# A change to a kernel

A Trainium2 kernel in raw Bass. Each change is traced through the code before it is run; then its result is given, and at the end why.

## The inputs

From the reference program:

~~~python
kernel_name = 'mk_adj_preln_d2_adj_r2_81eb5b'
_drawn_inputs = setup_inputs
def setup_inputs(seed: int=0):
    np.random.seed(seed)
    _w = jnp.asarray
    def _rec_inputs():
        import jax
        import jax.numpy as jnp
        _gk = jax.random.key(seed)
        x = -0.0005207 + 1.001 * jax.random.normal(jax.random.fold_in(_gk, 1), (8192, 128), jnp.float32)
        _w = (1.0 + jnp.arange(8192, dtype=jnp.float32)) ** (-0.5)
        _w = _w / _w.mean()
        _pij = jnp.clip(0.000488281 * _w[:, None] * _w[None, :], 0.0, 1.0)
        _a = jax.random.uniform(jax.random.fold_in(_gk, 2), (8192, 8192)) < _pij
        adj = _a.astype(jnp.int32)
        return (x, adj)
    x, adj = _rec_inputs()
    def _L0_gnn_setup():
        import jax, jax.numpy as jnp
        import numpy as np
        N = 4096
        D_IN = 128
        D_OUT = 128
        NEG_INF = -9000000000000000.0
        key = jax.random.key(seed)
        k1, k2, k3, k4 = jax.random.split(key, 4)
        node_features = jax.random.normal(k1, (N, D_IN), dtype=jnp.float32)
        adjacency_matrix = jax.random.randint(k2, (N, N), 0, 2, dtype=jnp.int32)
        W = jax.random.normal(k3, (D_OUT, D_IN), dtype=jnp.float32) / np.sqrt(D_IN)
        b_W = jnp.zeros((D_OUT,), dtype=jnp.float32)
        a_vec = jax.random.normal(k4, (2 * D_OUT,), dtype=jnp.float32) / np.sqrt(2 * D_OUT)
        b_a = jnp.zeros((1,), dtype=jnp.float32)
        return {'node_features': node_features, 'adjacency_matrix': adjacency_matrix, 'W': W, 'b_W': b_W, 'a_vec': a_vec, 'b_a': b_a}
    _L0_gnn_all = _L0_gnn_setup()
    _L0_gnn_in = {k: v for k, v in _L0_gnn_all.items() if k in ('W', 'b_W', 'a_vec', 'b_a')}
    del _L0_gnn_all
    def _L1_gnn_setup():
        import jax, jax.numpy as jnp
        import numpy as np
        N, F_IN, F_OUT = (4096, 128, 128)
        ALPHA = 0.2
        NEG = -9000000000000000.0
        key = jax.random.key(seed)
        k1, k2, k3, k4, k5 = jax.random.split(key, 5)
        h = jax.random.normal(k1, (N, F_IN), dtype=jnp.float32)
        adj = jax.random.randint(k2, (N, N), 0, 2, dtype=jnp.int32)
        W_w = jax.random.normal(k3, (F_IN, F_OUT), dtype=jnp.float32) / np.sqrt(F_IN)
        W_b = jax.random.normal(k4, (F_OUT,), dtype=jnp.float32) * 0.01
        a = jax.random.normal(k5, (2 * F_OUT, 1), dtype=jnp.float32) / np.sqrt(2 * F_OUT)
        return {'h': h, 'adj': adj, 'W_w': W_w, 'W_b': W_b, 'a': a}
    _L1_gnn_all = _L1_gnn_setup()
    _L1_gnn_in = {k: v for k, v in _L1_gnn_all.items() if k in ('W_w', 'W_b', 'a')}
    del _L1_gnn_all
    return {'x': x, 'adj': adj, 'L0_gnn_W': _L0_gnn_in['W'], 'L0_gnn_b_W': _L0_gnn_in['b_W'], 'L0_gnn_a_vec': _L0_gnn_in['a_vec'], 'L0_gnn_b_a': _L0_gnn_in['b_a'], 'L1_gnn_W_w': _L1_gnn_in['W_w'], 'L1_gnn_W_b': _L1_gnn_in['W_b'], 'L1_gnn_a': _L1_gnn_in['a']}
def setup_inputs(seed=0):
    import zlib
    import numpy as np
    out = dict(_drawn_inputs(seed))
    spreads = {'L0_gnn_b_W': (0.0, 0.1)}
    factors = {'L1_gnn_W_b': 6.954}
    for name, (base, spread) in spreads.items():
        noise = np.random.default_rng([zlib.crc32(name.encode()), seed]).standard_normal(out[name].shape)
        drawn = base * np.exp(spread * noise) if base else spread * noise
        out[name] = jnp.asarray(drawn.astype(out[name].dtype))
    for name, factor in factors.items():
        out[name] = (out[name] * factor).astype(out[name].dtype)
    return out
~~~

## The kernel

This version passes the check below. Parts that the changes do not touch are left out, as marked.

~~~python
import concourse.bass as bass
from concourse import mybir
from contextlib import ExitStack
import math
NODES = 8192
DIM = 128
LAYERS = 2
EPS = 1e-5
TILE = 128
TILES = NODES // TILE
QUADS = 4
QROWS = 32
SPAN = NODES // QUADS
RGROUPS = TILE // QROWS
BYTES = 4
BLOCKS = SPAN // (QROWS * BYTES)
CHUNKS = BLOCKS * BYTES
# ... lines 18 to 21 left out
ROW = 2 * PART
KAPPA = 4.0
LEAK = 0.2
NO_EDGE = 9e15
MAX_T, MAX_S, MAX_W, MAX_B, MIN_W = 4.0, 32.0, 1.0, 128.0, 2.0 ** -6
LIMITS = [MAX_W, MAX_B, MAX_S, MAX_T]
EDGE_WORD = 0x20202020
LOW_Z_WORD = [0x10101010, 0x02020202]
SHIFT_G1 = [0, 3]
SHIFT_G2 = [1, 4]
# ... lines 32 to 37 stand in the diff
class Tile:
    def __init__(self, k, u=None, step=2):
        self.k, self.u, self.step = k, u, step
        self.p, self.p4 = k % 2, k % 4
        self.t = k if u is None else step * u + k
        self.n = k // 2 if u is None else step // 2 * u + k // 2
        self.n4 = k // 4 if u is None else u + k // 4
    def plus(self, d):
        return Tile(self.k + d, self.u, self.step)
    @property
    def exists(self):
        return self.u is not None or 0 <= self.k < TILES
# ... lines 50 to 60 stand in the diff
        body(Tile(k))
def gat_kernel(nc, x, adj, w_0, b_w_0, a_vec_0, b_a_0, w_1, b_w_1, a_1, out):
    F32, F16, I8, I32, U32, FP8 = (mybir.dt.float32, mybir.dt.float16, mybir.dt.int8, mybir.dt.int32,
                                   mybir.dt.uint32, mybir.dt.float8e4)
    ALU, ACT, AX = mybir.AluOpType, mybir.ActivationFunctionType, mybir.AxisListType
    ds = bass.ds
    mask_dram = nc.dram_tensor("mask_bytes", (TILES // 2, 128, NODES), I8, kind="Internal").ap()
    rows_dram = [nc.dram_tensor(f"node_rows_{l}", (TILES, TILE, 2 * ROW), F16, kind="Internal").ap() for l in range(LAYERS)]
    st_dram = [nc.dram_tensor(f"neg_s_and_t_{l}", (2, NODES), F32, kind="Internal").ap() for l in range(LAYERS)]
    x1_dram = nc.dram_tensor("x_after_layer_0", (NODES, DIM), F32, kind="Internal").ap()
    with ExitStack() as ctx:
        def sb(name, shape, dt):
            return ctx.enter_context(nc.sbuf_tensor(name, shape, dt))
        def ps(name):
            return ctx.enter_context(nc.psum_tensor(name, [128, 512], F32))
        def sem(name):
            return ctx.enter_context(nc.semaphore(name))
        adj_sb = sb("adj_sb", [128, RGROUPS, SPAN], I32)
        sign_a = sb("sign_a", [128, 2, NODES], I8)
        sign_z = sb("sign_z", [128, 2, NODES], I8)
        pair_a = sb("pair_a", [128, NODES], I8)
# ... lines 82 to 92 stand in the diff
        h_sum = sb("h_sum", [128, DIM], F32)
        h_mean = sb("h_mean", [128, DIM], F32)
        part_a = sb("part_a", [128, 2, ROW], F32)
        part_ac = sb("part_ac", [128, 2, ROW], F32)
        joined = sb("joined", [128, 2, PART], F32)
        empty = sb("empty", [128, 2, 1], F32)
        den = sb("den", [128, 2, 1], F32)
        rden = sb("rden", [128, 2, 1], F32)
# ... lines 101 to 112 left out
        ident = sb("ident", [128, 128], F32)
# ... lines 114 to 121 left out
        id_and_a = [sb(f"id_and_a_{l}", [128, EXT], F32) for l in range(LAYERS)]
        w_ext = [sb(f"w_ext_{l}", [128, EXT], F32) for l in range(LAYERS)]
        bias = [sb(f"bias_{l}", [128, EXT], F32) for l in range(LAYERS)]
        n_limits = len(LIMITS)
        largest = sb("largest", [128, LAYERS * n_limits], F32)
        limit_row = sb("limit_row", [128, LAYERS * n_limits], F32)
        broken = sb("broken", [128, LAYERS * (n_limits + 1)], F32)
        verdict = sb("verdict", [128, 2], F32)
# ... lines 130 to 138 stand in the diff
        cast_done = sem("cast_done")
        packed, pair_stored, pair_loaded = sem("packed"), sem("pair_stored"), sem("pair_loaded")
        class LayerSems:
            def __init__(self, l):
                self.zsign_act, self.zsign_dve = sem(f"zsign_act_{l}"), sem(f"zsign_dve_{l}")
                self.edge_bits, self.turned = sem(f"edge_bits_{l}"), sem(f"turned_{l}")
                self.g1_ready, self.g_ready = sem(f"g1_ready_{l}"), sem(f"g_ready_{l}")
                self.tile_summed = sem(f"tile_summed_{l}")
                self.part_a, self.part_ac, self.fin = sem(f"part_a_{l}"), sem(f"part_ac_{l}"), sem(f"fin_{l}")
                self.x_old = [sem(f"x_old_{l}_{p}") for p in range(2)]
                self.x_stored = [sem(f"x_stored_{l}_{p}") for p in range(2)]
                self.stats, self.mean_var = sem(f"stats_{l}"), sem(f"mean_var_{l}")
                self.centred, self.var_eps, self.rstd = sem(f"centred_{l}"), sem(f"var_eps_{l}"), sem(f"rstd_{l}")
                self.turned_ps, self.centred_t = sem(f"turned_ps_{l}"), sem(f"centred_t_{l}")
                self.h_raw, self.ext = sem(f"h_raw_{l}"), sem(f"ext_{l}")
                self.h_sum, self.h_mean, self.st_kept = sem(f"h_sum_{l}"), sem(f"h_mean_{l}"), sem(f"st_kept_{l}")
# ... lines 155 to 162 stand in the diff
        broken_known, broken_counted, path_known = sem("broken_known"), sem("broken_counted"), sem("path_known")
        limits = sem("limits")
        x_src = [x, x1_dram]
        x_dst = [x1_dram, out]
        def row_slot(l, T):
            return (T.p4, T.n4) if l == 0 else (T.p, T.n)
        FIN = 6
        def x_of(l, T):
# ... lines 171 to 174 left out
        def _(sp):
            def load_adj(T, r):
                for a in range(QUADS):
                    sp.nop(nofuse=True)
                    sp.dma_start(adj_sb[QROWS * a:QROWS * (a + 1), r, :],
                                 adj[ds(T.t * TILE + QROWS * r, QROWS), SPAN * a:SPAN * (a + 1)]) \
                      .then_inc(adj_loaded[r], 16)
            def load_x_old(l, T):
                if T.u is not None or T.k >= 2:
                    sp.wait_ge(S[l].fin, FIN * (T.t - 1))
                sp.nop(nofuse=True)
                sp.dma_start(x_old[:, T.p, :], x_src[l][ds(T.t * TILE, TILE), :]).then_inc(S[l].x_old[T.p], 16)
            def store_x_new(l, T):
                sp.wait_ge(S[l].fin, FIN * (T.t + 1))
                sp.nop(nofuse=True)
                sp.dma_start(x_dst[l][ds(T.t * TILE, TILE), :], x_new[:, T.p, :]).then_inc(S[l].x_stored[T.p], 16)
            def store_rows(l, T):
                sp.wait_ge(S[l].low, T.t + 1)
                sp.nop(nofuse=True)
# ... lines 194 to 212 stand in the diff
                sp.dma_start(dst.rearrange("p (b k) r -> p b (k r)", k=BYTES),
                             src.rearrange("b (j k) r -> j b (k r)", k=BYTES)).then_inc(S[l].rows_loaded[g], 16)
# ... lines 215 to 221 stand in the diff
                sp.dma_start(a_raw[1][:], a_1.rearrange("(c p) o -> p (c o)", p=DIM)).then_inc(weights_loaded, 16)
                sp.dma_start(b_raw[0][:], b_w_0.rearrange("(p o) -> p o", o=1)).then_inc(weights_loaded, 16)
                sp.dma_start(b_raw[1][:], b_w_1.rearrange("(p o) -> p o", o=1)).then_inc(weights_loaded, 16)
                sp.dma_start(b_a_sb[:], b_a_0.partition_broadcast(128)).then_inc(weights_loaded, 16)
            for g in range(1, TILES // first):
                sp.dma_start(x_all[:, first * g:first * (g + 1), :], x_tiles[:, first * g:first * (g + 1), :]).then_inc(x_rest, 16)
            for r in range(RGROUPS):
                load_adj(Tile(0), r)
            def load_quadrant(a):
                for p in range(4):
                    sp.wait_ge(S[0].rows_stored[p], 16 * BLOCKS // 4 * (a + 1))
                for g in range(VGROUPS):
                    load_rows(0, a, g)
            for a in range(QUADS):
                for k in range(BLOCKS * a, BLOCKS * a + NODE_STEP):
                    store_rows(0, Tile(k))
                if a:
                    load_quadrant(a - 1)
# ... lines 240 to 246 stand in the diff
            def store_pair(T):
                sp.wait_ge(packed, T.t + 1)
                sp.nop(nofuse=True)
                sp.dma_start(mask_dram[ds(T.n, 1), :, :].rearrange("o p c -> p (o c)"), pair_a[:]).then_inc(pair_stored, 16)
            def load_pair(T):
                T.wait_before(sp, S[1].edge_bits, 1)
                sp.nop(nofuse=True)
                sp.dma_start(pair_a[:], mask_dram[ds(T.n, 1), :, :].rearrange("o p c -> p (o c)")).then_inc(pair_loaded, 16)
            def layer_0_tile(T):
                if T.plus(1).exists:
                    for r in range(RGROUPS):
                        sp.wait_ge(cast_done, RGROUPS * T.t + r + 1)
# ... lines 259 to 266 left out
            sweep(sp, layer_0_tile)
            load_x_old(0, Tile(TILES - 1))
            def reload_rows(g):
                for a in range(QUADS):
                    if (a, g) != (QUADS - 1, VGROUPS - 1):
# ... lines 272 to 280 left out
            store_pair(Tile(TILES - 1))
            sp.wait_ge(pair_stored, 16 * TILES // 2)
            load_pair(Tile(0))
            for g in range(1, VGROUPS - 1):
                sp.wait_ge(rows_free, g + 1)
                reload_rows(g)
            sp.wait_ge(S[0].tile_summed, TILES)
            reload_rows(VGROUPS - 1)
# ... lines 289 to 295 stand in the diff
            for p in range(2):
                sp.wait_ge(S[0].x_stored[p], 16 * TILES // 2)
            load_x_old(1, Tile(0))
            load_x_old(1, Tile(1))
            def layer_1_tile(T):
                if T.p == 1 and T.plus(1).exists:
                    load_pair(T.plus(1))
                if T.plus(-2).exists:
                    store_x_new(1, T.plus(-2))
                    load_x_old(1, T)
            for k in range(HEAD):
                layer_1_tile(Tile(k))
            with sp.Fori(HEAD // 2, TAIL // 2) as u:
# ... lines 309 to 313 left out
            store_x_new(1, Tile(TILES - 1))
            for p in range(2):
                sp.wait_ge(S[1].x_stored[p], 16 * TILES // 2)
        @block.gpsimd
        def _(pool):
            pool.memset(minus_half[:], -0.5).then_inc(ident_ready, 1)
            pool.memset(averager[:], 1.0 / NODES).then_inc(ident_ready, 1)
            pool.memset(ident[:], 0.0).then_inc(ident_ready, 1)
# ... lines 322 to 327 stand in the diff
                T.wait_before(pool, S[l].ext, 2)
                pool.nop(nofuse=True)
                pool.tensor_tensor(rstd[:, T.p, :], var_eps[:, T.p, :], minus_half[:], ALU.pow).then_inc(S[l].rstd, 1)
            def node_rest(l, T):
                pool.wait_ge(S[l].ext, T.t + 1)
                if T.u is None and T.k == 0:
                    if l:
                        pool.wait_ge(S[0].h_mean, 1)
# ... lines 336 to 346 left out
                if T.u is not None or used:
                    pool.wait_ge(S[l].rows_stored[slot], 16 * used)
                pool.nop(nofuse=True)
                pool.tensor_scalar(row_parts[:, slot, ROW:ROW + PART], ext[:, T.p, 0:PART], b_and_d[:, T.p, 1:2], 1.0,
                                   ALU.mult, ALU.mult).then_inc(S[l].high_d, 1)
            for l in range(LAYERS):
                if l:
                    pool.wait_ge(S[0].nat_ps, 1)
# ... lines 355 to 360 stand in the diff
                    if rest.exists:
                        node_rest(l, rest)
                sweep(pool, body, trail=1 - l, step=[NODE_STEP, 2][l])
        @block.tensor
        def _(pe):
            pe.wait_ge(weights_loaded, 7 * 16)
            pe.wait_ge(ident_ready, 4)
            for l in range(LAYERS):
                pe.transpose(ps_t[l][:, 0:128], w_raw[l][:], ident[:]).then_inc(setup_pe, 1)
            pe.wait_ge(setup_dve, LAYERS)
            w_oi = [w_raw[0], w_tr[1]]
            for l in range(LAYERS):
                pe.matmul(ps_h[:, 8 * l:8 * l + 5], w_oi[l][:], id_and_a[l][:, DIM:EXT], start=True, stop=True) \
                  .then_inc(setup_pe, 1)
                pe.matmul(acc[0][l][:, 0:EXT], b_wide[l][:], id_and_a[l][:], start=True, stop=True).then_inc(setup_pe, 1)
            pe.wait_ge(setup_dve, LAYERS + 1)
            def turn(l, T):
                pe.wait_ge(S[l].centred, T.t + 1)
                T.wait_before(pe, S[l].centred_t, 2)
                pe.transpose(ps_t[T.p][:, 0:DIM], centred[:, T.p, :], ident[:]).then_inc(S[l].turned_ps, 1)
            def project(l, T):
                pe.wait_ge(S[l].centred_t, T.t + 1)
                T.wait_before(pe, S[l].ext, 1)
                pe.matmul(ps_h[:, 0:EXT], centred_t[:, T.p, :], w_ext[l][:], start=True, stop=True).then_inc(S[l].h_raw, 1)
            def close_nodes(l):
# ... lines 386 to 391 stand in the diff
                if T.u is None and T.k == 0:
                    turn(0, T)
                    turn(0, T.plus(1))
                project(0, T)
                if T.plus(2).exists:
                    turn(0, T.plus(2))
            sweep(pe, first_nodes, step=NODE_STEP)
            close_nodes(0)
            turn_at, project_at = 8, 24
            for l in range(LAYERS):
                def tile(T):
                    pe.wait_ge(S[l].g_ready, T.t + 1)
                    T.wait_before(pe, S[l].part_a, 2)
                    T.wait_before(pe, S[l].part_ac, 2)
                    pe.nop(nofuse=True)
                    stationary = [m[:, T.p, :].bitcast(FP8).rearrange("p (b i k) -> p b k i", b=BLOCKS, k=BYTES)
                                  for m in (g1, g2)]
                    for c in range(CHUNKS):
                        if T.u is None and T.k == 0 and c % (CHUNKS // VGROUPS) == 0:
                            pe.wait_ge(S[l].rows_loaded[c // (CHUNKS // VGROUPS)], 16 * QUADS)
                        for s in range(2):
                            mm = pe.matmul(acc[T.p][s][:, 0:ROW], stationary[s][:, c // BYTES, c % BYTES, :],
                                           node_rows[:, c, ROW * s:ROW * (s + 1)],
                                           start=(c == 0), stop=(c == CHUNKS - 1), skip_group_check=True)
                        if l == 0 and T.u is None and T.k == TILES - 1 and c % (CHUNKS // VGROUPS) == CHUNKS // VGROUPS - 1 \
                                and c < CHUNKS - 1:
                            mm.then_inc(rows_free, 1)
                        if l == 0 and T.plus(-2).exists:
                            if c == turn_at:
                                turn(1, T.plus(-2))
                            if c == project_at:
                                project(1, T.plus(-2))
                    mm.then_inc(S[l].tile_summed, 1)
                if l == 1:
                    pe.wait_ge(broken_known, 1)
                    pe.matmul(ps_mean[:, DIM:DIM + LAYERS * (n_limits + 1)], averager[:], broken[:], start=True, stop=True) \
                      .then_inc(broken_counted, 1)
# ... lines 429 to 434 stand in the diff
                        turn(1, Tile(k))
                        project(1, Tile(k))
                    close_nodes(1)
        @block.scalar
        def _(act):
            def node_copy(l, T):
                act.wait_ge(S[l].turned_ps, T.t + 1)
                T.wait_before(act, S[l].h_raw, 2)
                nc.scalar.copy(centred_t[:, T.p, :], ps_t[T.p][:, 0:DIM]).then_inc(S[l].centred_t, 1)
            def node_high(l, T):
# ... lines 445 to 449 left out
                if T.u is not None or used:
# ... lines 451 to 458 left out
            def cast(T, r):
                if r == 0 and (T.u is not None or T.k >= 2):
                    act.wait_ge(S[0].edge_bits, T.t - 1)
                    act.wait_ge(packed, T.t - 1)
                act.wait_ge(adj_loaded[r], 16 * QUADS * (T.t + 1))
                nc.scalar.activation(sign_a[:, T.p, SPAN * r:SPAN * (r + 1)], adj_sb[:, r, :], ACT.Sign, scale=-1.0) \
                  .then_inc(cast_done, 1)
            def z_sign(l, T, r):
                if r == 0:
                    T.wait_before(act, S[l].turned, 2)
                nc.scalar.activation(sign_z[:, T.p, SPAN * r:SPAN * (r + 1)], t_row[:], ACT.Sign, scale=-1.0,
                                     bias=neg_s[:, ds(RGROUPS * T.t + r, 1)]).then_inc(S[l].zsign_act, 1)
            def part_one(l, T):
                act.wait_ge(S[l].tile_summed, T.t + 1)
# ... lines 473 to 478 stand in the diff
                    act.wait_ge(S[l - 1].part_ac, TILES)
                    act.wait_ge(S[l - 1].part_a, TILES)
                nc.scalar.activation(coef_a[:], nat[:, 0:TILES], ACT.Exp, scale=-1.0).then_inc(S[l].coefs, 1)
                nc.scalar.activation(coef_c[:], nat[:, 0:TILES], ACT.Exp, scale=-LEAK).then_inc(S[l].coefs, 1)
            def first_nodes(T):
                if T.u is None and T.k == 0:
                    node_copy(0, T)
                if T.plus(1).exists:
                    node_copy(0, T.plus(1))
                node_high(0, T)
                if T.u is None and T.k >= TILES - RGROUPS:
                    cast(Tile(0), T.k - (TILES - RGROUPS))
            sweep(act, first_nodes, step=NODE_STEP)
# ... lines 492 to 499 stand in the diff
            cast(Tile(1), 2)
            cast(Tile(1), 3)
            for r in range(2):
                z_sign(0, Tile(1), r)
            def layer_0_tile(T):
                before, done, ahead = T.plus(-2), T.plus(-1), T.plus(2)
                if done.exists:
# ... lines 507 to 511 left out
                if ahead.exists:
                    z_sign(0, ahead, 0)
                    cast(ahead, 1)
                    z_sign(0, ahead, 1)
                    cast(ahead, 2)
                if before.exists:
                    node_high(1, before)
                if ahead.exists:
# ... lines 520 to 527 stand in the diff
                for r in range(2):
                    z_sign(1, Tile(k), r)
            def layer_1_tile(T):
                if T.plus(-1).exists:
                    part_one(1, T.plus(-1))
                if T.plus(2).exists:
                    for r in range(2):
                        z_sign(1, T.plus(2), r)
            sweep(act, layer_1_tile, trail=1)
        @block.vector
        def _(dve):
# ... lines 539 to 564 left out
            dve.wait_ge(weights_loaded, 7 * 16)
            dve.wait_ge(ident_ready, 4)
            steps = sem("setup_steps")
# ... lines 568 to 573 left out
            for l in range(LAYERS):
                ia = id_and_a[l]
                step(nc.vector.tensor_copy(ia[:, 0:DIM], ident[:]))
# ... lines 577 to 581 left out
                step(nc.vector.tensor_scalar(b_wide[l][:], ident[:], 0.0, b_raw[l][:, 0:1], ALU.mult, ALU.add))
            settle()
            for l in range(LAYERS):
                dve.wait_ge(setup_pe, l + 1)
                nc.vector.tensor_copy(w_tr[l][:], ps_t[l][:, 0:128]).then_inc(setup_dve, 1)
# ... lines 587 to 590 left out
            for l in range(LAYERS):
                step(nc.vector.tensor_copy(w_ext[l][:, DIM:EXT], ps_h[:, 8 * l:8 * l + 5]))
                step(nc.vector.tensor_copy(bias[l][:], acc[0][l][:, 0:EXT]))
# ... lines 594 to 620 left out
            def z_sign(l, T, r):
                if T.u is None and T.k < 2 and l:
                    dve.wait_ge(S[l - 1].turned, TILES)
                T.wait_before(dve, S[l].turned, 2)
                nc.vector.tensor_scalar(sign_z[:, T.p, SPAN * r:SPAN * (r + 1)], t_row[:],
                                        neg_s[:, ds(RGROUPS * T.t + r, 1)], -1.0, ALU.is_gt, ALU.mult) \
                  .then_inc(S[l].zsign_dve, 1)
            def mask_bits(l, T):
                if l == 0:
                    dve.wait_ge(cast_done, RGROUPS * (T.t + 1))
# ... lines 631 to 634 left out
                dve.wait_ge(S[l].zsign_act, 2 * (T.t + 1))
                dve.wait_ge(S[l].zsign_dve, 2 * (T.t + 1))
                bits = sign_z[:, T.p, :].bitcast(U32)
                nc.vector.scalar_tensor_tensor(out=bits, in0=bits, scalar=LOW_Z_WORD[T.p], in1=edges,
                                               op0=ALU.bitwise_xor, op1=ALU.bitwise_and).then_inc(S[l].edge_bits, 1)
            def pack(T):
                edges, pair = sign_a[:, T.p, :].bitcast(U32), pair_a[:].bitcast(U32)
                if T.p == 0:
                    if T.u is not None or T.k:
# ... lines 644 to 649 left out
            def turn_bits(l, T):
                dve.wait_ge(S[l].edge_bits, T.t + 1)
                if T.u is None and T.k < 2 and l:
                    dve.wait_ge(S[l - 1].tile_summed, TILES)
                T.wait_before(dve, S[l].tile_summed, 2)
                nc.vector.transpose(g2[:, T.p, :].bitcast(U32).rearrange("p (b r i) -> p r b i", r=RGROUPS, i=QROWS),
                                    sign_z[:, T.p, :].bitcast(U32).rearrange("p (r b i) -> p r b i", r=RGROUPS, i=QROWS)) \
                  .then_inc(S[l].turned, 1)
            def split_g1(l, T):
                dve.wait_ge(S[l].turned, T.t + 1)
# ... lines 660 to 667 left out
            def finish_weigh(l, T):
                dve.wait_ge(S[l].part_a, T.t + 1)
                dve.wait_ge(S[l].tile_summed, T.t + 1)
                nc.vector.scalar_tensor_tensor(out=part_ac[:, T.p, :], in0=acc[T.p][1][:, 0:ROW], scalar=coef_c[:, ds(T.t, 1)],
                                               in1=part_a[:, T.p, :], op0=ALU.mult, op1=ALU.add).then_inc(S[l].part_ac, 1)
            def finish_join(l, T):
                dve.wait_ge(S[l].part_ac, T.t + 1)
                nc.vector.tensor_tensor(joined[:, T.p, :], part_ac[:, T.p, 0:PART], part_ac[:, T.p, PART:ROW], ALU.add) \
# ... lines 676 to 689 left out
            def finish_add(l, T):
                dve.wait_ge(S[l].fin, FIN * T.t + 5)
                dve.wait_ge(S[l].x_old[T.p], 16 * (T.n + 1))
                if T.u is not None or T.k >= 2:
# ... lines 694 to 703 left out
                ins.then_inc(limits, 1)
                dve.wait_ge(limits, n_limit_steps[0])
            def keep_largest(l, k, values):
                limit_step(nc.vector.tensor_reduce(largest[:, n_limits * l + k:n_limits * l + k + 1], values, AX.X, ALU.max,
                                                   apply_absolute_value=True))
            def measure_layer(l):
                keep_largest(l, 0, w_ext[l][:, 0:DIM])
# ... lines 711 to 717 stand in the diff
                    limit_step(nc.vector.tensor_scalar(broken[:, LAYERS * n_limits + l:LAYERS * n_limits + l + 1],
# ... lines 719 to 724 stand in the diff
                limit_step(nc.vector.tensor_reduce(verdict[:, 1:2], counts[:, LAYERS * n_limits:], AX.X, ALU.max))
                limit_step(nc.vector.tensor_scalar(verdict[:, 0:1], verdict[:, 0:1], 0.0, None, ALU.is_gt))
# ... lines 727 to 754 stand in the diff
                if behind.exists:
                    node_low(0, behind, 0)
                if ahead.exists:
                    node_mean(0, ahead)
                if behind.exists:
                    node_low(0, behind, 1)
# ... lines 761 to 767 stand in the diff
            for l in range(LAYERS):
                open_layer(l)
                def tile(T):
                    ahead, done, before = T.plus(1), T.plus(-1), T.plus(-2)
                    done_nodes, before_nodes = l == 0 and done.exists, l == 0 and before.exists
                    if ahead.exists:
                        z_sign(l, ahead, 2)
                    if done.exists:
# ... lines 776 to 788 left out
                    if ahead.exists:
                        if l == 0 and T.u is None and T.k < 1:
# ... lines 791 to 802 left out
                    if done_nodes:
                        node_stats(1, done)
                    if before_nodes:
                        node_low(1, before, 0)
                    if done_nodes:
                        node_mean(1, done)
                    if before_nodes:
                        node_low(1, before, 1)
# ... lines 811 to 816 stand in the diff
        h_all = wide[:, 0:NODES].rearrange("p (t d) -> p t d", d=DIM)
        score = wide[:, NODES:2 * NODES]
        t_wide = masks[:].rearrange("p m s c -> p (m s c)").bitcast(F32)
        adj_rows = adj_sb[:].rearrange("p r c -> p (r c)")
        limit = adj_rows.bitcast(F32)
        row_max, row_sum, row_scale = den[:, 0, :], empty[:, 0, :], rden[:, 0, :]
        scalar_of = nat[:, 0:TILES]
        class GeneralSems:
            def __init__(self, l):
                self.x_loaded, self.x_normal, self.scaled = sem(f"gx_loaded_{l}"), sem(f"gx_normal_{l}"), sem(f"gx_scaled_{l}")
                self.node_steps, self.turned, self.copied = sem(f"gnode_steps_{l}"), sem(f"gturned_{l}"), sem(f"gcopied_{l}")
                self.projected, self.node_done = sem(f"gprojected_{l}"), sem(f"gnode_done_{l}")
                self.nat_turned, self.nat_copied = sem(f"gnat_turned_{l}"), sem(f"gnat_copied_{l}")
                self.st_stored, self.t_loaded = sem(f"gst_stored_{l}"), sem(f"gt_loaded_{l}")
                self.rows_loaded, self.row_steps = sem(f"grows_loaded_{l}"), sem(f"grow_steps_{l}")
                self.shifted, self.exp_done = sem(f"gshifted_{l}"), sem(f"gexp_done_{l}")
                self.p_turned, self.p_copied, self.p_used = sem(f"gp_turned_{l}"), sem(f"gp_copied_{l}"), sem(f"gp_used_{l}")
                self.x_done, self.x_stored = sem(f"gx_done_{l}"), sem(f"gx_stored_{l}")
        G = [GeneralSems(l) for l in range(LAYERS)]
        general_block = ctx.enter_context(nc.Block())
        def in_order(eng, counter, base, steps):
            done = [0]
            def step(ins):
# ... lines 840 to 842 left out
                eng.wait_ge(counter, base + done[0])
                eng.nop(nofuse=True)
            return step
        @general_block.sync
        def _(sp):
            with sp.If(sp.value_load(use_general[0:1, 0:1]) > 0):
                for l in range(LAYERS):
                    g = G[l]
                    with sp.Fori(0, TILES) as t:
                        sp.dma_start(x_old[:, 0, :], x_src[l][ds(t * TILE, TILE), :]).then_inc(g.x_loaded, 16)
# ... lines 853 to 855 left out
                    sp.dma_start(st_dram[l].rearrange("c (t m) -> (c t) m", m=TILE), nat_t[:]).then_inc(g.st_stored, 16)
                    sp.wait_ge(g.st_stored, 16)
                    sp.dma_start(t_wide, st_dram[l][1, :].partition_broadcast(128)).then_inc(g.t_loaded, 16)
                    with sp.Fori(0, TILES) as t:
                        sp.dma_start(adj_rows, adj[ds(t * TILE, TILE), :]).then_inc(g.rows_loaded, 16)
                        sp.dma_start(x_old[:, 0, :], x_src[l][ds(t * TILE, TILE), :]).then_inc(g.rows_loaded, 16)
                        sp.wait_ge(g.x_done, t + 1)
                        sp.nop(nofuse=True)
                        sp.dma_start(x_dst[l][ds(t * TILE, TILE), :], x_new[:, 0, :]).then_inc(g.x_stored, 16)
# ... lines 865 to 867 left out
        def _(pool):
            with pool.If(pool.value_load(use_general[0:1, 0:1]) > 0):
                for l in range(LAYERS):
                    with pool.Fori(0, TILES) as t:
# ... lines 872 to 875 left out
        def _(pe):
            with pe.If(pe.value_load(use_general[0:1, 0:1]) > 0):
                for l in range(LAYERS):
                    g = G[l]
                    with pe.Fori(0, TILES) as t:
                        pe.wait_ge(g.x_normal, t + 1)
                        pe.nop(nofuse=True)
                        pe.transpose(ps_t[0][:, 0:DIM], centred[:, 0, :], ident[:]).then_inc(g.turned, 1)
# ... lines 884 to 889 left out
                    pe.transpose(ps_t[0][:, 0:128], nat[:], ident[:]).then_inc(g.nat_turned, 1)
                    pe.wait_ge(g.nat_copied, 1)
                    with pe.Fori(0, TILES) as t:
                        pe.wait_ge(g.exp_done, t + 1)
                        pe.nop(nofuse=True)
                        for c in range(TILES):
                            pe.transpose(ps_t[0][:, 0:TILE], score[:, c * TILE:(c + 1) * TILE], ident[:]).then_inc(g.p_turned, 1)
                            pe.wait_ge(g.p_copied, TILES * t + c + 1)
                            pe.nop(nofuse=True)
                            pe.matmul(acc[0][0][:, 0:DIM], centred_t[:, 0, :], h_all[:, c, :],
# ... lines 900 to 905 left out
        def _(act):
            with act.If(act.value_load(use_general[0:1, 0:1]) > 0):
                for l in range(LAYERS):
                    g = G[l]
                    with act.Fori(0, TILES) as t:
                        act.wait_ge(g.turned, t + 1)
                        act.nop(nofuse=True)
                        nc.scalar.copy(centred_t[:, 0, :], ps_t[0][:, 0:DIM]).then_inc(g.copied, 1)
                        act.wait_ge(g.node_done, t + 1)
                        act.nop(nofuse=True)
                    with act.Fori(0, TILES) as t:
# ... lines 917 to 919 left out
                        with act.Fori(0, TILES) as c:
                            act.wait_ge(g.p_turned, TILES * t + c + 1)
                            act.nop(nofuse=True)
                            nc.scalar.copy(centred_t[:, 0, :], ps_t[0][:, 0:TILE]).then_inc(g.p_copied, 1)
# ... lines 924 to 926 left out
        def _(dve):
            node_steps, row_steps = 5, 7
            with dve.If(dve.value_load(use_general[0:1, 0:1]) > 0):
                for l in range(LAYERS):
                    g = G[l]
                    with dve.Fori(0, TILES) as t:
# ... lines 933 to 945 left out
                        step(nc.vector.tensor_copy(nat[:].rearrange("p (c t) -> p c t", c=2)[:, :, ds(t, 1)],
# ... lines 947 to 952 left out
                    nc.vector.tensor_copy(nat_t[:], ps_t[0][:, 0:128]).then_inc(g.nat_copied, 1)
                    dve.wait_ge(g.t_loaded, 16)
                    with dve.Fori(0, TILES) as t:
# ... lines 956 to 972 left out
                        nc.vector.scalar_tensor_tensor(out=x_new[:, 0, :], in0=acc[0][0][:, 0:DIM], scalar=row_scale,
# ... lines 974 to 992 left out
~~~

## The check

Each version is built for the chip and then run in the instruction-level simulator with its race detector on. The run must end, and the outputs must be finite and agree with the reference within bounds. A version can fail by a data race, a semaphore race, a deadlock, NaN or inf, wrong values, a read of memory that it has not written, or a refusal by the build. The simulator fills memory that was never written with NaN and refuses most reads of bytes that still belong to an earlier tile.

## Change 1, to the kernel above

~~~diff
--- before.py
+++ after.py
@@ -32,6 +32,8 @@
 KEEP_WORD = [0x30303030, 0x06060606]
 VGROUPS = 4
 PER_GROUP = BLOCKS // VGROUPS
+X_GROUP = 16
+X_HEAD = 8
 HEAD = 4
 TAIL = 62
 NODE_STEP = 4
@@ -50,11 +52,11 @@
     def wait_before(self, eng, sem, back):
         if self.u is not None or self.k - back >= 0:
             eng.wait_ge(sem, self.t - back + 1)
-def sweep(eng, body, trail=0, step=2):
+def sweep(eng, body, trail=0, step=2, head=HEAD):
     end = TILES - step
-    for k in range(HEAD):
+    for k in range(head):
         body(Tile(k))
-    with eng.Fori(HEAD // step, end // step) as u:
+    with eng.Fori(head // step, end // step) as u:
         for k in range(step):
             body(Tile(k, u, step))
     for k in range(end, TILES + trail):
@@ -82,11 +84,13 @@
         masks = sb("masks", [128, 2, 2, NODES], I8)
         g1, g2 = masks[:, 0, :, :], masks[:, 1, :, :]
         x_all = masks[:].rearrange("p m s c -> p (m s c)").bitcast(F32).rearrange("p (t d) -> p t d", d=DIM)
+        picks = sign_z[:].rearrange("p s c -> p (s c)").bitcast(F32)
+        pick_s = picks[:, 0:RGROUPS * 128].rearrange("p (r q) -> p r q", q=128)
+        pick_t = picks[:, RGROUPS * 128:(RGROUPS + BLOCKS) * 128].rearrange("p (b q) -> p b q", q=128)
         t_row = sb("t_row", [128, SPAN], F32)
         node_rows = sb("node_rows", [128, CHUNKS, 2 * ROW], F16)
         nat = sb("nat", [128, 2 * TILES], F32)
         nat_t = sb("nat_t", [128, TILE], F32)
-        s_strip = sb("s_strip", [128, TILES * RGROUPS], F32)
         neg_s = sb("neg_s", [128, TILES * RGROUPS], F32)
         coef_a = sb("coef_a", [128, TILES], F32)
         coef_c = sb("coef_c", [128, TILES], F32)
@@ -130,9 +134,10 @@
         use_general = sb("use_general", [128, 1], I32)
         acc = [[ps(f"acc_{p}_{s}") for s in range(2)] for p in range(2)]
         ps_t = [ps(f"ps_t_{p}") for p in range(2)]
+        t_banks = acc[0] + acc[1]
         ps_h = ps("ps_h")
         ps_mean = ps("ps_mean")
-        weights_loaded, ident_ready = sem("weights_loaded"), sem("ident_ready")
+        weights_loaded, ident_ready, picks_ready = sem("weights_loaded"), sem("ident_ready"), sem("picks_ready")
         setup_pe, setup_dve = sem("setup_pe"), sem("setup_dve")
         x_head, x_rest, rows_free = sem("x_head"), sem("x_rest"), sem("rows_free")
         adj_loaded = [sem(f"adj_loaded_{r}") for r in range(RGROUPS)]
@@ -155,8 +160,9 @@
                 self.b_and_d, self.high_b, self.high_d, self.low = \
                     sem(f"b_and_d_{l}"), sem(f"high_b_{l}"), sem(f"high_d_{l}"), sem(f"low_{l}")
                 self.rows_stored = [sem(f"rows_stored_{l}_{p}") for p in range(4 - 2 * l)]
-                self.nat_ps, self.nat_sb, self.nat_stored = sem(f"nat_ps_{l}"), sem(f"nat_sb_{l}"), sem(f"nat_stored_{l}")
-                self.t_row, self.s_strip = sem(f"t_row_{l}"), sem(f"s_strip_{l}")
+                self.nat_ps, self.nat_sb = sem(f"nat_ps_{l}"), sem(f"nat_sb_{l}")
+                self.s_picked, self.t_picked = sem(f"s_picked_{l}"), sem(f"t_picked_{l}")
+                self.t_row_dve, self.t_row_act = sem(f"t_row_dve_{l}"), sem(f"t_row_act_{l}")
                 self.neg_s, self.mean_kept, self.coefs = sem(f"neg_s_{l}"), sem(f"mean_kept_{l}"), sem(f"coefs_{l}")
                 self.rows_loaded = [sem(f"rows_loaded_{l}_{g}") for g in range(VGROUPS)]
         S = [LayerSems(l) for l in range(LAYERS)]
@@ -194,19 +200,6 @@
                 slot, _ = row_slot(l, T)
                 sp.dma_start(rows_dram[l][ds(T.t, 1), :, :].rearrange("o p r -> p (o r)"), row_parts[:, slot, :]) \
                   .then_inc(S[l].rows_stored[slot], 16)
-            def spread_layer(l):
-                sp.wait_ge(S[l].nat_sb, 1)
-                sp.dma_start(st_dram[l].rearrange("c (t m) -> (c t) m", m=TILE), nat_t[:]).then_inc(S[l].nat_stored, 16)
-                sp.wait_ge(S[l].nat_stored, 16)
-                if l:
-                    sp.wait_ge(S[l - 1].zsign_dve, 2 * TILES)
-                    sp.wait_ge(S[l - 1].zsign_act, 2 * TILES)
-                for a in range(QUADS):
-                    quad = slice(QROWS * a, QROWS * (a + 1))
-                    sp.dma_start(s_strip[quad, :].rearrange("p (g i) -> p g i", i=QROWS),
-                                 st_dram[l][0, :].rearrange("(g p i) -> p g i", p=QROWS, i=QROWS)).then_inc(S[l].s_strip, 16)
-                    sp.dma_start(t_row[quad, :],
-                                 st_dram[l][1, SPAN * a:SPAN * (a + 1)].partition_broadcast(QROWS)).then_inc(S[l].t_row, 16)
             def load_rows(l, a, g):
                 src = rows_dram[l][BLOCKS * a + PER_GROUP * g:BLOCKS * a + PER_GROUP * (g + 1), :, :]
                 dst = node_rows[QROWS * a:QROWS * (a + 1), BYTES * PER_GROUP * g:BYTES * PER_GROUP * (g + 1), :]
@@ -215,7 +208,7 @@
             sp.dma_start(w_raw[0][:], w_0).then_inc(weights_loaded, 16)
             sp.dma_start(w_raw[1][:], w_1).then_inc(weights_loaded, 16)
             x_tiles = x.rearrange("(t m) d -> m t d", m=TILE)
-            first = 8
+            first = X_GROUP
             sp.dma_start(x_all[:, 0:first, :], x_tiles[:, 0:first, :]).then_inc(x_head, 16)
             with nc.allow_non_contiguous_dma(reason="weight vectors onto partitions, once"):
                 sp.dma_start(a_raw[0][:], a_vec_0.rearrange("(c p) -> p c", p=DIM)).then_inc(weights_loaded, 16)
@@ -240,7 +233,6 @@
                 with sp.Fori(BLOCKS // NODE_STEP * a + 1, BLOCKS // NODE_STEP * (a + 1)) as u:
                     for k in range(NODE_STEP):
                         store_rows(0, Tile(k, u, NODE_STEP))
-            spread_layer(0)
             load_quadrant(QUADS - 1)
             load_x_old(0, Tile(0))
             load_x_old(0, Tile(1))
@@ -289,7 +281,6 @@
             store_x_new(0, Tile(TILES - 1))
             store_rows(1, Tile(TILES - 2))
             store_rows(1, Tile(TILES - 1))
-            spread_layer(1)
             for p in range(2):
                 sp.wait_ge(S[1].rows_stored[p], 16 * TILES // 2)
             load_rows(1, QUADS - 1, VGROUPS - 1)
@@ -322,6 +313,17 @@
             pool.wait_ge(ident_ready, 3)
             pool.affine_select(out=ident[:], in_=ident[:], compare_op=ALU.not_equal, fill=1.0, base=0,
                                pattern=[[-1, 128]], channel_multiplier=1).then_inc(ident_ready, 1)
+            pool.wait_ge(ident_ready, 4)
+            t_columns = ident[:, TILES:2 * TILES].rearrange("p (a b) -> p b a", a=QUADS)
+            def build_picks():
+                for r in range(RGROUPS):
+                    pool.tensor_copy(pick_s[:, r, :].rearrange("p (a i) -> p a i", a=QUADS),
+                                     ident[:, QROWS * r:QROWS * (r + 1)].unsqueeze(1).to_broadcast([128, QUADS, QROWS])) \
+                        .then_inc(picks_ready, 1)
+                for b in range(BLOCKS):
+                    pool.tensor_copy(pick_t[:, b, :].rearrange("p (a i) -> p a i", a=QUADS),
+                                     t_columns[:, b, :].unsqueeze(2).to_broadcast([128, QUADS, QROWS])).then_inc(picks_ready, 1)
+            build_picks()
             nat_v = nat[:].rearrange("p (c t) -> p c t", c=2)
             def node_step(l, T):
                 pool.wait_ge(S[l].var_eps, T.t + 1)
@@ -355,6 +357,9 @@
                     pool.wait_ge(S[0].coefs, 2)
                     pool.wait_ge(limits, n_limits)
                 def body(T):
+                    if l and T.u is None and T.k == TILES - 2:
+                        pool.wait_ge(S[0].turned, TILES)
+                        build_picks()
                     if T.exists:
                         node_step(l, T)
                     rest = T.plus(l - 1)
@@ -386,6 +391,17 @@
                 pe.wait_ge(S[l].st_kept, TILES)
                 pe.wait_ge(S[l].centred_t, TILES)
                 pe.transpose(ps_t[0][:, 0:128], nat[:], ident[:]).then_inc(S[l].nat_ps, 1)
+                pe.wait_ge(picks_ready, (l + 1) * (RGROUPS + BLOCKS))
+                for r in range(RGROUPS):
+                    pe.matmul(ps_t[1][:, TILES * r:TILES * (r + 1)], pick_s[:, r, :], nat[:, 0:TILES], start=True, stop=True) \
+                      .then_inc(S[l].s_picked, 1)
+                if l:
+                    pe.wait_ge(S[l - 1].part_a, TILES)
+                    pe.wait_ge(S[l - 1].part_ac, TILES)
+                pe.wait_ge(S[l].nat_sb, 1)
+                for b in range(BLOCKS):
+                    pe.matmul(t_banks[b // 4][:, 128 * (b % 4):128 * (b % 4 + 1)], pick_t[:, b, :], nat_t[:],
+                              start=True, stop=True).then_inc(S[l].t_picked, 1)
                 pe.wait_ge(S[l].h_sum, TILES)
                 pe.matmul(ps_mean[:, 0:DIM], averager[:], h_sum[:], start=True, stop=True).then_inc(S[l].h_mean, 1)
             def first_nodes(T):
@@ -429,6 +445,9 @@
                 if l == 0:
                     pe.wait_ge(S[0].mean_kept, 1)
                     pe.wait_ge(S[0].nat_sb, 1)
+                    pe.wait_ge(S[0].neg_s, 1)
+                pe.wait_ge(S[l].t_row_dve, 2)
+                pe.wait_ge(S[l].t_row_act, 2)
                 sweep(pe, tile)
                 if l == 0:
                     for k in range(TILES - 2, TILES):
@@ -473,6 +492,15 @@
                 T.wait_before(act, S[l].part_ac, 2)
                 nc.scalar.activation(part_a[:, T.p, :], acc[T.p][0][:, 0:ROW], ACT.Copy, scale=coef_a[:, ds(T.t, 1)]) \
                   .then_inc(S[l].part_a, 1)
+            def keep_t(l):
+                if l:
+                    act.wait_ge(S[l - 1].zsign_act, 2 * TILES)
+                    act.wait_ge(S[l - 1].zsign_dve, 2 * TILES)
+                for j in range(2, 4):
+                    act.wait_ge(S[l].t_picked, 4 * (j + 1))
+                    nc.scalar.copy(t_row[:, 512 * j:512 * (j + 1)], t_banks[j][:]).then_inc(S[l].t_row_act, 1)
+                act.wait_ge(S[l].t_row_act, 2)
+                act.wait_ge(S[l].t_row_dve, 2)
             def open_layer(l):
                 act.wait_ge(S[l].st_kept, TILES)
                 if l:
@@ -492,8 +520,8 @@
             open_layer(0)
             cast(Tile(1), 0)
             cast(Tile(1), 1)
+            keep_t(0)
             act.wait_ge(S[0].neg_s, 1)
-            act.wait_ge(S[0].t_row, 16 * QUADS)
             act.wait_ge(S[0].coefs, 2)
             for r in range(2):
                 z_sign(0, Tile(0), r)
@@ -520,8 +548,8 @@
                     cast(ahead, 3)
             sweep(act, layer_0_tile, trail=2)
             open_layer(1)
+            keep_t(1)
             act.wait_ge(S[1].neg_s, 1)
-            act.wait_ge(S[1].t_row, 16 * QUADS)
             act.wait_ge(S[1].coefs, 2)
             act.wait_ge(S[0].turned, TILES)
             for k in range(2):
@@ -711,7 +739,7 @@
                 keep_largest(l, 1, bias[l][:, 0:DIM])
                 keep_largest(l, 2, nat[:, 0:TILES])
                 keep_largest(l, 3, nat[:, TILES:2 * TILES])
-            def choose_path():
+            def mark_broken():
                 for l in range(LAYERS):
                     for k in range(n_limits):
                         limit_step(nc.vector.memset(limit_row[:, n_limits * l + k:n_limits * l + k + 1], LIMITS[k]))
@@ -719,6 +747,7 @@
                                                        largest[:, n_limits * l:n_limits * l + 1], MIN_W, None, ALU.is_lt))
                 nc.vector.tensor_tensor(broken[:, 0:LAYERS * n_limits], largest[:], limit_row[:], ALU.is_gt) \
                     .then_inc(broken_known, 1)
+            def choose_path():
                 dve.wait_ge(broken_counted, 1)
                 counts = ps_mean[:, DIM:DIM + LAYERS * (n_limits + 1)]
                 limit_step(nc.vector.tensor_reduce(verdict[:, 0:1], counts[:, 0:LAYERS * n_limits], AX.X, ALU.max))
@@ -727,28 +756,32 @@
                 limit_step(nc.vector.tensor_scalar(verdict[:, 1:2], verdict[:, 1:2], 128.0 / NODES, None, ALU.is_ge))
                 nc.vector.tensor_tensor(use_general[:], verdict[:, 0:1], verdict[:, 1:2], ALU.max).then_inc(path_known, 1)
             def open_layer(l):
+                dve.wait_ge(S[l].nat_ps, 1)
+                if l:
+                    dve.wait_ge(S[l - 1].t_picked, BLOCKS)
+                    dve.wait_ge(S[l - 1].zsign_act, 2 * TILES)
+                    dve.wait_ge(S[l - 1].zsign_dve, 2 * TILES)
+                nc.vector.tensor_copy(nat_t[:], ps_t[0][:, 0:128]).then_inc(S[l].nat_sb, 1)
+                dve.wait_ge(S[l].s_picked, RGROUPS)
+                nc.vector.tensor_copy(neg_s[:].rearrange("p (t r) -> p r t", r=RGROUPS),
+                                      ps_t[1][:, 0:RGROUPS * TILES].rearrange("p (r t) -> p r t", r=RGROUPS)) \
+                    .then_inc(S[l].neg_s, 1)
+                measure_layer(l)
+                if l == LAYERS - 1:
+                    mark_broken()
+                for j in range(2):
+                    dve.wait_ge(S[l].t_picked, 4 * (j + 1))
+                    nc.vector.tensor_copy(t_row[:, 512 * j:512 * (j + 1)], t_banks[j][:]).then_inc(S[l].t_row_dve, 1)
                 dve.wait_ge(S[l].h_mean, 1)
                 nc.vector.tensor_copy(h_mean[:], ps_mean[:, 0:DIM]).then_inc(S[l].mean_kept, 1)
-                dve.wait_ge(S[l].nat_ps, 1)
-                if l:
-                    dve.wait_ge(S[l - 1].nat_stored, 16)
-                nc.vector.tensor_copy(nat_t[:], ps_t[0][:, 0:128]).then_inc(S[l].nat_sb, 1)
-                measure_layer(l)
-                if l == LAYERS - 1:
-                    dve.wait_ge(S[l].mean_kept, 1)
-                    choose_path()
-                dve.wait_ge(S[l].s_strip, 16 * QUADS)
-                if l:
-                    dve.wait_ge(S[l - 1].zsign_act, 2 * TILES)
-                    dve.wait_ge(S[l - 1].zsign_dve, 2 * TILES)
-                nc.vector.transpose(neg_s[:], s_strip[:]).then_inc(S[l].neg_s, 1)
                 dve.wait_ge(S[l].neg_s, 1)
-                dve.wait_ge(S[l].t_row, 16 * QUADS)
+                dve.wait_ge(S[l].t_row_dve, 2)
+                dve.wait_ge(S[l].t_row_act, 2)
                 dve.wait_ge(S[l].mean_kept, 1)
                 dve.wait_ge(S[l].coefs, 2)
             def first_nodes(T):
-                if T.u is None and T.k == HEAD - 1:
-                    dve.wait_ge(x_rest, 16 * (TILES // 8 - 1))
+                if T.u is None and T.k == X_HEAD - 1:
+                    dve.wait_ge(x_rest, 16 * (TILES // X_GROUP - 1))
                 ahead, behind = T.plus(2), T.plus(-2)
                 if ahead.exists:
                     node_stats(0, ahead)
@@ -761,7 +794,7 @@
                 if ahead.exists:
                     node_centre(0, ahead)
                 node_ext(0, T)
-            sweep(dve, first_nodes, step=NODE_STEP)
+            sweep(dve, first_nodes, step=NODE_STEP, head=X_HEAD)
             for k in range(TILES - 2, TILES):
                 for s in range(2):
                     node_low(0, Tile(k), s)
@@ -811,6 +844,8 @@
                     if done_nodes:
                         node_centre(1, done)
                 tile(Tile(-1))
+                if l == LAYERS - 1:
+                    choose_path()
                 sweep(dve, tile, trail=2 - l)
         fast_path.close()
         wide = node_rows[:].rearrange("p c r -> p (c r)").bitcast(F32)
~~~

### Trace

1. The hunks, in order.
   - Constants `X_GROUP` = 16 and `X_HEAD` = 8; `sweep` gains `head`.
   - `picks`, `pick_s` and `pick_t` alias `sign_z`; `s_strip` is removed.
   - `t_banks` names the four `acc` banks; `picks_ready`, `s_picked`, `t_picked`, `t_row_dve` and `t_row_act` are new.
   - SP loses `spread_layer`; the first x load is 16 tiles.
   - Pool builds picks at the start and again at layer 1, k = 62.
   - PE `close_nodes` adds 4 matmuls into `ps_t[1]` and 16 into `t_banks`, and waits are added before the tile sweep.
   - ACT gains `keep_t`.
   - DVE splits `choose_path` into `mark_broken` and a later `choose_path`, and reorders `open_layer`.

2. Do the loop trips still cover every tile? For DVE, head 8 and step 4 give `Fori(2, 15)`, so tiles 0–7, 8–59 and 60–63. The other engines keep head 4. `x_rest` receives 3 DMAs, 48 in all, against `16 * (TILES // X_GROUP - 1)` = 48. Tile 9 is the furthest `ahead` at k = 7, inside the first 16, and the wait precedes every tile from 16 up. The `x_head` wait is left out.

3. Do the picks fit and select the right values? BLOCKS = 2048/128 = 16. `pick_s` takes 512 floats and `pick_t` 2048; 2560 floats is 10240 of 16384 bytes in `sign_z`.
   - `pick_s[p, r, (a,i)]` = ident[p, 32r+i], so the product is nat[32r+i, t]. It is stored at column 4t+r, which is node 128t+32r+i. The old strip transpose gave st[32·col+i], the same node.
   - `pick_t` selects row 64+16a+b of `nat_t`, placed at columns 128b+m: node 2048a+128b+m, as the old broadcast had. Bank b//4 and copy slice 512j agree.

4. Are the operands legal? Pool touches only SBUF (`ident`, `sign_z`). Each matmul output is 64 or 128 fp32 columns inside one bank. Every group is one matmul with `start=True`; the Trainium skill's PSUM page says this clears bits over the bank but not data, and no group here accumulates later.

5. Who else uses `sign_z`? In layer 0, ACT reaches `z_sign` after `keep_t(0)`, which waits `t_picked` 16, and after `neg_s`, which follows `s_picked` 4. DVE reaches it after `t_row_act` 2, which lies behind `t_picked` 16. In layer 1, Pool rewrites it after `pool.wait_ge(S[0].turned, TILES)`, behind the last transpose out of it. Initial picks read `ident` after `ident_ready` 4.

6. Can Pool's wait at k = 62 lock up? Layer 1 steps by 2, so k = 62 is met once, in the tail. `turned` reaching 64 needs `turn_bits(0, 63)`, which needs `tile_summed` 62, that is tile 61. During that tile PE turns and projects layer-1 tile 59, which Pool has already served. No cycle appears. `picks_ready` then goes 20 to 40, the value PE wants at l = 1.

7. Is `nat` overwritten by layer 1 under the new `s_picked` reads? Pool waits `limits` at `n_limits` = 4. Those increments come from `measure_layer(0)`, which DVE issues after `dve.wait_ge(S[l].s_picked, RGROUPS)`. The reads are finished first.

8. `nat_t` and `neg_s`/`t_row` reuse: DVE waits `S[l - 1].t_picked` 16 before rewriting `nat_t`, and both zsign counts of 128 before `neg_s` and `t_row`. ACT's `keep_t(1)` waits the same two counts. The general path is partly left out.

9. PSUM banks, `ps_t` and `acc`.
   - `ps_t[1]`: the picks come after `centred_t` 64. `turn(1, 1)` needs `neg_s`, and `pe.wait_ge(S[0].neg_s, 1)` is there.
   - `acc`: layer 1 picks wait `part_a` and `part_ac` at 64. Copies wait 4, 8, 12 and 16, so each bank is full before it is read. The sweep waits both `t_row` counts of 2.

10. Removed SP waits: `nat_sb`, `nat_stored` and the zsign counts guarded only the strip and `t_row`. `load_quadrant(QUADS - 1)` keeps its own `rows_stored` waits, and layer 1 loads keep theirs.

11. `ps_mean`: what orders its users in layer 1? PE writes columns 0–127 in `close_nodes(1)` and raises `S[1].h_mean`. It then runs `pe.wait_ge(broken_known, 1)` and a matmul into `ps_mean[:, DIM:DIM + LAYERS * (n_limits + 1)]`, columns 128–137 of the same 2 KiB bank.
   - The old DVE order was `h_mean` copy, `dve.wait_ge(S[l].mean_kept, 1)`, then `choose_path`, which raised `broken_known`. PE's second write therefore followed the copy.
   - The new order is `mark_broken()` (raising `broken_known`), two `t_row` copies, `h_mean` wait, then `tensor_copy(h_mean[:], ps_mean[:, 0:DIM])`. The old `mean_kept` wait is gone from before the increment.

12. Does another line order the count matmul and that copy?
   - PE's `t_row_dve` and `t_row_act` waits stand after the matmul, and neither covers `mean_kept`. The `mean_kept` wait on PE is under `if l == 0`.
   - In the other direction, DVE waits `broken_counted` only in `choose_path`, after `tile(Tile(-1))`. The `h_mean` semaphore was raised by the earlier matmul.
   - So PE may write the bank while DVE reads it, all partitions of both. The columns are disjoint, yet the PSUM page says a TensorE write against a VectorE read of one bank and quadrant collides whatever the bytes.

13. How likely is the overlap? DVE has two 512-column copies between `broken_known` and its read, so the small matmul will often finish first. It can also slip, since PE must first pass `h_sum` and the `h_mean` matmul: if that is late, both the copy and the count matmul become ready together. A detector that goes by ordering and banks meets it on any schedule; one that goes by bytes or by actual overlap may not.

14. `choose_path` itself: the count matmul precedes PE's sweep and needs only `broken_known`, so `broken_counted` arrives. Values remain right either way.

15. Weighing: selection, aliasing, space and waits close. One unordered pair remains, PE's count matmul against DVE's `h_mean` copy in the `ps_mean` bank at layer 1. The expected failure is a PSUM bank conflict reported as a data race; the doubt is whether disjoint columns with a usual time gap get reported.

Verdict before the run: it fails with a data race (chance of passing: 39 in 100).

### Result

The version failed with a data race.

~~~text
PsumBankConflict: PSUM bank conflict (core 0): DVE READ(ps_mean) and the earlier PE WRITE(ps_mean) both use PSUM bank 7, partitions 0-31, and nothing orders them: the earlier instruction is PE instruction #8499 and engine DVE is only synchronized with PE instructions through #8498.
Prior Instruction I-2650 :  PE Matmult wait:S[broken_known]>=1 out=[dt.float32@ps_mean_set+128:[[512, 128], [1, 10]]] in=[dt.float32@broken_set:[[10, 128], [1, 10]], dt.float32@averager_set:[[128, 128], [1, 128]]] start_tensor_calc=True stop_tensor_calc=True tile_size=(128, 128) tile_position=(0, 0)  update:S[broken_counted]++1
Current Instruction I-5318 : DVE TensorCopy wait:S[h_mean_1]>=1 out=[dt.float32@h_mean_set:[[128, 128], [1, 128]]] in=[dt.float32@ps_mean_set:[[512, 128], [1, 128]]]  update:S[mean_kept_1]++1
~~~

## Trying a fix

Steps 11 and 12 found it: `I-2650`, PE's count matmul behind `broken_known`, writes bank 7 while `I-5318`, DVE's copy behind `h_mean_1`, reads it. DVE is synchronized only through #8498, one short of #8499. PE must also wait for layer 1's `mean_kept`, as it did implicitly before.

~~~diff
--- before.py
+++ after.py
@@ -440,4 +440,5 @@
                     mm.then_inc(S[l].tile_summed, 1)
                 if l == 1:
+                    pe.wait_ge(S[1].mean_kept, 1)
                     pe.wait_ge(broken_known, 1)
                     pe.matmul(ps_mean[:, DIM:DIM + LAYERS * (n_limits + 1)], averager[:], broken[:], start=True, stop=True) \
~~~

The copy that raises `S[1].mean_kept` now completes before the count matmul starts. It needs only `t_picked` and `h_mean`, both raised in `close_nodes(1)`, so no cycle forms; DVE asks for `broken_counted` only later, in `choose_path`. The count of 1 is the semaphore's only increment. Early `mark_broken` stays. The remaining risk is a second conflict hidden by this stop, in the left-out lines or the general path, which reuses many of these buffers. Chance of passing: 85 in 100.

The patched version passed the check.

The run confirms that one wait removes the conflict and that no second fault stops this check; the patched version was not run on a chip. The patch cures the fault. The count matmul can no longer overlap DVE's two `t_row` copies; nothing else of the change is lost. The forecast's "It needs only `t_picked` and `h_mean`" is false: `open_layer(1)` first waits for `nat_ps`, `s_picked`, both zsign counts and layer 0's `t_picked`. None of these waits for the count matmul, so the conclusion that no cycle forms stands.

## Why change 1 failed

The deciding rule is the bank rule of the Trainium skill's PSUM page: a TensorE write and a VectorE read that access one bank and quadrant at the same time collide, even at disjoint columns. Before the change, DVE waited for `mean_kept` ahead of `choose_path`, which raised `broken_known`, so the copy was over first.

A run on the chip could go wrong. If the two accesses overlap, the PSUM page gives `PSUM_COLLISION`, status 1004, and mostly wrong read data. How often they would overlap is not run.

The trace in hindsight. Steps 11 and 12 decided it, and they hold: the pair they leave unordered is the one reported, and the missing `mean_kept` wait is what the patched version supplies on PE.

The result settles step 13's doubt: accesses by two engines to disjoint columns in one bank and quadrant, with nothing ordering them, are reported. Step 2 left the `x_head` wait open, because that line is left out, and step 8 left the general path open, because parts of it are left out. The patched version's pass showed no fault there, but whether that run entered the general path, which stands behind `use_general`, is not printed. Step 14's "Values remain right either way" is true only where the two accesses do not overlap; on a chip an overlap can give DVE wrong values for `h_mean`.

To carry over. When a change moves a semaphore increment ahead of an engine's PSUM access, check whether a waiter on another engine accesses the same bank and quadrant, at whatever columns, and whether any remaining wait still orders the two accesses.
